# Start-up reordering in both phases: constants load with its own semaphore, DVE preparation moved into the pipeline, spare-row store moved to SP, and first-tile ordering in the expert phase

A Trainium2 kernel in raw Bass, reviewed for correctness before it was run.

## The reference

~~~python
import numpy as np
import jax
import jax.numpy as jnp
def _softmax(x, axis=-1):
    return jax.nn.softmax(x, axis=axis)
def _gelu(x):
    return jax.nn.gelu(x, approximate=True)
def _silu(x):
    return jax.nn.silu(x)
def _sigmoid(x):
    return jax.nn.sigmoid(x)
def _layernorm(x, axis=-1, eps=1e-05):
    m = jnp.mean(x, axis=axis, keepdims=True)
    v = jnp.var(x, axis=axis, keepdims=True)
    return (x - m) / jnp.sqrt(v + eps)
def _scatter_add(tgt, idx, src, axis=0):
    return tgt.at[idx].add(src)
def _segment_sum(src, seg, n):
    return jax.ops.segment_sum(src, seg, n)
kernel_name = 'mk_xattn_ffn_d1_seqx_r4_2f1d88'
def setup_inputs(seed: int=0):
    np.random.seed(seed)
    _w = jnp.asarray
    def _rec_inputs():
        import jax
        import jax.numpy as jnp
        _rk = jax.random.key(seed)
        x = -0.0002928 + 1 * jax.random.normal(jax.random.fold_in(_rk, 1), (32, 128, 256), jnp.float32)
        _lenS = 128 - jax.random.randint(jax.random.fold_in(_rk, 7), (32,), 0, max(1, 128 // 4) + 1, jnp.int32)
        _lenS2 = 128 - jax.random.randint(jax.random.fold_in(_rk, 8), (32,), 0, max(1, 128 // 4) + 1, jnp.int32)
        _ctx_1024P = jax.random.normal(jax.random.fold_in(_rk, 11), (32, 16, 256), jnp.float32)
        _ctx_1024c = jax.random.dirichlet(jax.random.fold_in(_rk, 511), 0.3 * jnp.ones((16,), jnp.float32), (32, 128))
        _ctx_1024t = jnp.einsum('bsk,bkd->bsd', _ctx_1024c, _ctx_1024P)
        _ctx_1024t = _ctx_1024t * jax.lax.rsqrt(jnp.mean(jnp.square(_ctx_1024t)) + 1e-12) * 0.953939
        ctx_1024 = -1.39393e-06 + 0.999914 * (_ctx_1024t + 0.3 * jax.random.normal(jax.random.fold_in(_rk, 611), (32, 128, 256), jnp.float32))
        return (x, ctx_1024)
    x, ctx_1024 = _rec_inputs()
    def _L0_xattn_setup():
        import jax, jax.numpy as jnp
        import numpy as np
        HEADS = 16
        key = jax.random.key(seed)
        k1, k2, k3, k4 = jax.random.split(key, 4)
        B, T, S, W = (2, 512, 512, 256)
        x = jax.random.normal(k1, (B, T, W), dtype=jnp.float32)
        cond_k = jax.random.normal(k2, (B, S, W), dtype=jnp.float32)
        cond_v = jax.random.normal(k3, (B, S, W), dtype=jnp.float32)
        w_proj = jax.random.normal(k4, (W, W), dtype=jnp.float32) * 0.02
        b_proj = jnp.zeros((W,), dtype=jnp.float32)
        return {'x': x, 'cond_k': cond_k, 'cond_v': cond_v, 'w_proj': w_proj, 'b_proj': b_proj}
    _L0_xattn_all = _L0_xattn_setup()
    _L0_xattn_in = {k: v for k, v in _L0_xattn_all.items() if k in ('w_proj', 'b_proj')}
    del _L0_xattn_all
    def _L0_ffn_setup():
        import jax, jax.numpy as jnp
        import numpy as np
        D_MODEL, D_FF, N_EXP = (256, 1024, 8)
        key = jax.random.key(seed)
        ks = jax.random.split(key, 8)
        s = lambda fan_in: 1.0 / np.sqrt(fan_in)
        x = jax.random.normal(ks[0], (4, 512, D_MODEL), dtype=jnp.float32)
        Wr = jax.random.uniform(ks[1], (N_EXP, D_MODEL), jnp.float32, -s(D_MODEL), s(D_MODEL))
        br = jax.random.uniform(ks[2], (N_EXP,), jnp.float32, -s(D_MODEL), s(D_MODEL))
        W1 = jax.random.uniform(ks[3], (N_EXP, D_FF, D_MODEL), jnp.float32, -s(D_MODEL), s(D_MODEL))
        b1 = jax.random.uniform(ks[4], (N_EXP, D_FF), jnp.float32, -s(D_MODEL), s(D_MODEL))
        W2 = jax.random.uniform(ks[5], (N_EXP, D_MODEL, D_FF), jnp.float32, -s(D_FF), s(D_FF))
        b2 = jax.random.uniform(ks[6], (N_EXP, D_MODEL), jnp.float32, -s(D_FF), s(D_FF))
        return {'x': x, 'Wr': Wr, 'br': br, 'W1': W1, 'b1': b1, 'W2': W2, 'b2': b2}
    _L0_ffn_all = _L0_ffn_setup()
    _L0_ffn_in = {k: v for k, v in _L0_ffn_all.items() if k in ('Wr', 'br', 'W1', 'b1', 'W2', 'b2')}
    del _L0_ffn_all
    return {'x': x, 'ctx_1024': ctx_1024, 'L0_xattn_w_proj': _L0_xattn_in['w_proj'], 'L0_xattn_b_proj': _L0_xattn_in['b_proj'], 'L0_ffn_Wr': _L0_ffn_in['Wr'], 'L0_ffn_br': _L0_ffn_in['br'], 'L0_ffn_W1': _L0_ffn_in['W1'], 'L0_ffn_b1': _L0_ffn_in['b1'], 'L0_ffn_W2': _L0_ffn_in['W2'], 'L0_ffn_b2': _L0_ffn_in['b2']}
def reference(x, ctx_1024, L0_xattn_w_proj, L0_xattn_b_proj, L0_ffn_Wr, L0_ffn_br, L0_ffn_W1, L0_ffn_b1, L0_ffn_W2, L0_ffn_b2):
    import jax
    import jax.numpy as jnp
    def _L0_xattn_ref(x, cond_k, cond_v, w_proj, b_proj):
        import jax, jax.numpy as jnp
        import numpy as np
        HEADS = 16
        B, T, W = x.shape
        S = cond_k.shape[1]
        H = HEADS
        d = W // H
        scale = 1.0 / jnp.sqrt(jnp.sqrt(jnp.float32(d)))
        q = x.reshape(B, T, H, d) * scale
        k = cond_k.reshape(B, S, H, d) * scale
        v = cond_v.reshape(B, S, H, d)
        scores = jnp.einsum('bthd,bshd->bhts', q, k)
        w = jax.nn.softmax(scores.astype(jnp.float32), axis=-1).astype(scores.dtype)
        out = jnp.einsum('bhts,bshd->bthd', w, v).reshape(B, T, W)
        return out @ w_proj.T + b_proj
    def _L0_ffn_ref(x, Wr, br, W1, b1, W2, b2):
        import jax, jax.numpy as jnp
        import numpy as np
        D_MODEL, D_FF, N_EXP = (256, 1024, 8)
        B, S, D = x.shape
        xf = x.reshape(-1, D)
        logits = xf @ Wr.T + br
        expert_idx = jnp.argmax(logits, axis=-1)
        h = jax.nn.relu(jnp.einsum('td,efd->etf', xf, W1) + b1[:, None, :])
        y = jnp.einsum('etf,edf->etd', h, W2) + b2[:, None, :]
        out = y[expert_idx, jnp.arange(xf.shape[0])]
        return out.reshape(B, S, D)
    x = x + _L0_xattn_ref(_layernorm(x, axis=-1), ctx_1024, ctx_1024, L0_xattn_w_proj, L0_xattn_b_proj)
    x = x + _L0_ffn_ref(_layernorm(x, axis=-1), L0_ffn_Wr, L0_ffn_br, L0_ffn_W1, L0_ffn_b1, L0_ffn_W2, L0_ffn_b2)
    return x
_drawn_inputs = setup_inputs
def setup_inputs(seed=0):
    import zlib
    import numpy as np
    out = dict(_drawn_inputs(seed))
    spreads = {'L0_xattn_b_proj': (0.0, 0.1)}
    factors = {'L0_ffn_b1': 4.106, 'L0_ffn_b2': 3.228}
    for name, (base, spread) in spreads.items():
        noise = np.random.default_rng([zlib.crc32(name.encode()), seed]).standard_normal(out[name].shape)
        drawn = base * np.exp(spread * noise) if base else spread * noise
        out[name] = jnp.asarray(drawn.astype(out[name].dtype))
    for name, factor in factors.items():
        out[name] = (out[name] * factor).astype(out[name].dtype)
    return out
~~~

## The kernel before

This version passed the check below.

Parts that the change does not touch are left out, as marked.

~~~python
from contextlib import ExitStack
import concourse.bass as bass
import numpy as np
from concourse import mybir
P = 128
D = 256
H = 16
DH = D // H
PAIRS = H // 2
NB = 32
TOK = NB * P
E = 8
F = 1024
KC = D // P
FC = F // P
TILES = TOK // P + E - 1
REGION = TOK + P
SPARE = E * REGION
ROW = D + 16
NOWHERE = 1.0e6
SCALE = 1.0 / DH ** 0.5
EPS = 1e-5
# ... lines 23 to 27 left out
ALU = mybir.AluOpType
ACT = mybir.ActivationFunctionType
AX = mybir.AxisListType
CONST_COLS = {}
CONST_WIDTH = 0
# ... lines 33 to 37 left out
RING = (("p0", 0), ("p1", 0), ("q_a", -1), ("q_b", -1), ("n", 3), ("p2", 0), ("p3", 0), ("o", 1))
UNROLL = 4
FIRST_A, LAST_A = -5, NB + 4
LOOP_A = (2, 7)
FIRST_F, LAST_F = -3, TILES + 1
LOOP_F = (1, 9)
def uses_before(step):
    return sum(1 for s in range(FIRST_A, step) for _, lag in RING if 0 <= s - lag < NB)
STEADY = uses_before(UNROLL * LOOP_A[0]) - len(RING) * UNROLL * LOOP_A[0]
class Step:
# ... lines 48 to 65 left out
    def bank(self, name):
        if self.fixed:
            return self.ring(name) % 2
        return (STEADY + [n for n, _ in RING].index(name)) % 2
def walk(engine, first, last, loop, count, body):
    for s in range(first, UNROLL * loop[0]):
        body(Step(s // UNROLL, s % UNROLL, count))
# ... lines 73 to 89 left out
def build(nc, x, ctx_rows, ctx_heads, w_proj_t, b_proj, wr_t, b_r, experts, b1_cols, b2, consts, out):
    routed = nc.dram_tensor("routed", (SPARE + P, ROW), F32).ap()
    x_rows = x.rearrange("b t d -> (b t) d")
    out_rows = out.rearrange("b t d -> (b t) d")
    with ExitStack() as ctx:
        def sb(name, shape, dt, where=None):
            return (where or ctx).enter_context(nc.sbuf_tensor(name, shape, dt))
        def sem(name):
            return ctx.enter_context(nc.semaphore(name))
        def sems(name):
            return [sem(f"{name}{i}") for i in range(2)]
        psum_s = [ctx.enter_context(nc.psum_tensor(f"scores{h}", [P, PAIRS, P], F32)) for h in range(2)]
        psum_r = [ctx.enter_context(nc.psum_tensor(f"transfer{i}", [P, 512], F32)) for i in range(2)]
        psum_m = [ctx.enter_context(nc.psum_tensor(f"sums{i}", [P, 512], F32)) for i in range(2)]
        cst = sb("cst", [P, CONST_WIDTH], F32)
        def const(name):
            a, b = CONST_COLS[name]
            return cst[:, a:b]
        ident = const("ident")
        before = sb("before", [P, P], BF16)
        ones_bf = sb("ones_bf", [P, P], BF16)
        b_proj_parts = sb("b_proj_parts", [P, D], BF16)
        w_proj_sb = sb("w_proj_sb", [P, KC, D], F32)
        wr_sb = sb("wr_sb", [P, KC, E], F32)
        b1_sb = sb("b1_sb", [P, E, FC], F32)
        w_sb = sb("w_sb", [P, 4 * E, F], F32)
        taken = sb("taken", [P, E], BF16)
        pad = sb("pad", [P, ROW], F32)
        pad_row = sb("pad_row", [P, E], I32)
        tile_row = sb("tile_row", [P, TILES], I32)
        tile_expert = sb("tile_expert", [P, TILES], I32)
        consts_in = sem("consts_in")
        consts_set = sem("consts_set")
        experts_in = sem("experts_in")
        spare_written = sem("spare_written")
        counted, plan, pads_placed, pads_out, tables = (
            sem("counted"), sem("plan"), sem("pads_placed"), sem("pads_out"), sem("tables"))
        x_in, row_out = ([sem(f"{n}{i}") for i in range(4)] for n in ("x_in", "row_out"))
        k_in, v_in, xr_in = sems("k_in"), sems("v_in"), sems("xr_in")
        stats1, root1, shift1, norm1 = sem("stats1"), sem("root1"), sem("shift1"), sem("norm1")
        q_lo = sem("q_lo")
        k_neg, k_split, k_ready = sem("k_neg"), sem("k_split"), sem("k_ready")
        scores_done = sems("scores_done")
        row_max = sem("row_max")
        shifted_done = sems("shifted_done")
        ring_full, ring_read = sem("ring_full"), sem("ring_read")
        pv_done, pv_read, back_done = sem("pv_done"), sem("pv_read"), sem("back_done")
        recip_done, o_done = sem("recip_done"), sem("o_done")
        proj_done, x2_done = sem("proj_done"), sem("x2_done")
        stats2, root2, shift2, norm2 = sem("stats2"), sem("root2"), sem("shift2"), sem("norm2")
        logits_done, logits_read = sem("logits_done"), sem("logits_read")
        choice, hot_done = sem("choice"), sem("hot_done")
        rank_done, taken_done, place, place_done = sem("rank_done"), sem("taken_done"), sem("place"), sem("place_done")
        number_set = sem("number_set")
        CHAIN = 3
        CONSTS_IN = 16 * 6
        CONSTS_SET = 7
        NUMBERS = 9
        SMALL = 384
        QUAD = 4
        a = ExitStack()
        with a:
            b_proj_sb = sb("b_proj_sb", [P, D], F32, a)
            b_r_sb = sb("b_r_sb", [P, E], F32, a)
            x_sb = [sb(f"x_sb{i}", [P, D], F32, a) for i in range(4)]
# ... lines 155 to 158 left out
            k_parts = [sb(f"k_parts{i}", [P, PAIRS, P], F32R, a) for i in range(2)]
            k_t = sb("k_t", [P, PAIRS, 2, P], F32R, a)
            shifted = [sb(f"shifted{i}", [P, PAIRS, P], F32, a) for i in range(2)]
            p_t = sb("p_t", [P, H, P], F32, a)
# ... lines 163 to 184 left out
            spot_i = [sb(f"spot_i{i}", [P, 1], U32, a) for i in range(4)]
            def pad_experts(queue, which):
                queue.wait_ge(pads_placed, 1)
                for e in which:
                    first = queue.value_load(pad_row[0:1, e:e + 1], min_val=0, max_val=SPARE)
                    queue.dma_start(routed[bass.ds(first, P), :], pad[:, :]).then_inc(pads_out, 16)
            block = a.enter_context(nc.Block())
            @block.sync
            def _(sp):
                sp.dma_start(cst[:, :], consts).then_inc(consts_in, 16)
                def step(s):
                    if s.has(-1, 1):
                        sp.wait_ge(scores_done[1], s.item(-1))
                    elif s.has(-1):
                        sp.wait_ge(consts_set, CONSTS_SET)
                    if s.has(-5):
                        p = s.side(-5, 4)
                        if s.fixed and s.has(-5, 4):
                            sp.wait_ge(norm1, s.item(-5) - 3)
                        sp.dma_start(x_sb[p][:, :], x_rows[bass.ds(s.item(-5) * P, P), :]).then_inc(x_in[p], 16)
                    if s.has(-1):
                        p = s.side(-1)
                        sp.wait_ge(k_split, s.item(-1) + 1)
                        for h in range(2):
                            sp.dma_start(k_t[64 * h:64 * h + 64, :, h, :].bitcast(F32), k_parts[p][64 * h:64 * h + 64, :, :].bitcast(F32)).then_inc(k_ready, 16)
                        if s.has(-1, 2):
                            sp.wait_ge(pv_done, s.item(-1) - 1)
                        sp.dma_start(v_one[p][:, :, :].rearrange("p h e -> p (h e)"), ctx_rows[bass.ds(s.item(-1) * P, P), :]).then_inc(v_in[p], 16)
                    if s.has(1):
                        p = s.side(1)
                        if s.has(1, 2):
                            sp.wait_ge(x2_done, s.item(1) - 1)
                        sp.dma_start(xr_sb[p][:, :], x_rows[bass.ds(s.item(1) * P, P), :]).then_inc(xr_in[p], 16)
                    if s.has(-4):
                        p = s.side(-4)
                        if s.has(-4, 2):
                            sp.wait_ge(k_split, s.item(-4) - 1)
                        for h in range(2):
                            sp.dma_start(k_raw[p][64 * h:64 * h + 64, :, :],
                                         spread(ctx_heads[bass.ds(s.item(-4), 1), h].rearrange("b d j s -> (b d) (j s)"), 0, 4)
                                         ).then_inc(k_in[p], 16)
                    if s.has(0):
                        sp.dma_start(w_sb[:, bass.ds(s.item(0), 1), :].rearrange("p c f -> p (c f)"),
                                     experts[bass.ds(s.item(0), 1)].rearrange("c p f -> (c p) f")).then_inc(experts_in, 16)
                walk(sp, FIRST_A, LAST_A, (LOOP_A[0], LOOP_A[1] - 1), NB, step)
                pad_experts(sp, range(0, E, 2))
            @block.gpsimd
            def _(pool):
                pool.memset(pad[:, :], 0.0).then_inc(number_set, 1)
                for p in range(4):
                    pool.memset(row[p][:, D:ROW], 0.0).then_inc(number_set, 1)
                pool.wait_ge(consts_in, CONSTS_IN)
                pool.wait_ge(number_set, 5)
                pool.memset(pad[:, D:D + 1], NOWHERE).then_inc(consts_set, 1)
                for p in range(4):
                    pool.tensor_scalar(row[p][:, D:D + 1], const("lane"), float((p - UNROLL) * P), None, ALU.add).then_inc(number_set, 1)
                def step(s):
                    if s.has(3):
                        p = s.side(3)
                        pool.wait_ge(stats2, CHAIN * (s.item(3) + 1))
                        if s.has(3, 2):
                            pool.wait_ge(norm2, s.item(3) - 1)
                        pool.tensor_tensor(rs2[p][:, :], ve2[p][:, :], const("power"), ALU.pow).then_inc(root2, 1)
                    if s.has(-3):
                        q = s.side(-3)
                        pool.wait_ge(stats1, CHAIN * (s.item(-3) + 1))
                        if s.has(-3, 2):
                            pool.wait_ge(norm1, s.item(-3) - 1)
                        pool.tensor_tensor(rs1[q][:, :], ve1[q][:, :], const("power"), ALU.pow).then_inc(root1, 1)
                    if s.has(3):
                        pool.wait_ge(root2, s.item(3) + 1)
                    if s.has(-3):
                        pool.wait_ge(root1, s.item(-3) + 1)
                    if s.has(3):
# ... lines 259 to 261 left out
                        else:
                            pool.wait_ge(number_set, 6 + r)
                        pool.tensor_tensor(row[r][:, D:D + 1], row[r][:, D:D + 1], const("round"), ALU.add).then_inc(number_set, 1)
                        pool.tensor_scalar(nm2[p][:, :], mv2[p][:, 0:1], rs2[p][:, 0:1], -1.0, ALU.mult, ALU.mult).then_inc(shift2, 1)
                    if s.has(-3):
                        pool.tensor_scalar(nm1[q][:, :], mv1[q][:, 0:1], rs1[q][:, 0:1], -1.0, ALU.mult, ALU.mult).then_inc(shift1, 1)
                    if s.has(-2):
                        p = s.side(-2)
# ... lines 270 to 272 left out
                    if s.has(-2):
# ... lines 274 to 277 left out
                        x_heads = xn[:, :].rearrange("p (h d) -> p h d", h=H)
                        pool.tensor_tensor(lo[0], x_heads, hi[0], ALU.subtract).then_inc(q_lo, 1)
                    if s.has(5):
                        pool.wait_ge(number_set, NUMBERS + s.item(5) + 1)
                        pool.wait_ge(place_done, s.item(5) + 1)
                    if s.has(-2):
                        pool.tensor_tensor(lo[1], x_heads, hi[1], ALU.subtract).then_inc(q_lo, 1)
                    if s.has(5):
                        r = s.side(5, 4)
                        pool.indirect_dma_start(
                            out=routed, out_offset=bass.IndirectOffsetOnAxis(ap=spot_i[r][:, 0:1], axis=0),
                            in_=row[r][:, :], in_offset=None).then_inc(row_out[r], 16)
                walk(pool, FIRST_A, LAST_A, LOOP_A, NB, step)
                for p in range(4):
                    pool.wait_ge(row_out[p], 16 * (NB // 4))
                pool.wait_ge(spare_written, 16)
            @block.scalar
            def _(act):
                act.dma_start(b_proj_sb[:, :], spread(b_proj, 0, P)).then_inc(consts_in, 16)
                act.dma_start(w_proj_sb[:, :, :], w_proj_t.rearrange("(c p) n -> p c n", p=P)).then_inc(consts_in, 16)
                act.dma_start(wr_sb[:, :, :], wr_t.rearrange("(c p) n -> p c n", p=P)).then_inc(consts_in, 16)
                act.dma_start(b_r_sb[:, :], spread(b_r, 0, P)).then_inc(consts_in, 16)
                act.dma_start(b1_sb[:, :, :], b1_cols).then_inc(consts_in, 16)
                act.wait_ge(consts_set, CONSTS_SET)
                act.dma_start(routed[SPARE:SPARE + P, :], pad[:, :]).then_inc(spare_written, 16)
                def read_ring(s, name, out, func, scale=1.0):
                    n = s.ring(name)
                    act.wait_ge(ring_full, n + 1)
                    src = psum_r[s.bank(name)][:, 0:out.free_size()]
                    if len(out.shape) == 3:
                        src = src.rearrange("p (c t) -> p c t", c=out.shape[1])
                    act.activation(out, src, func, scale=scale).then_inc(ring_read, 1)
                def step(s):
                    if s.has(3):
# ... lines 312 to 314 left out
                    if s.has(1):
                        act.wait_ge(pv_done, s.item(1) + 1)
                        act.activation(pv_t[:, :, :], psum_m[0][:, :].rearrange("p (g t) -> p g t", t=P), ACT.Copy).then_inc(pv_read, 1)
                    if s.has(0):
                        for n in range(2):
# ... lines 320 to 341 left out
                    if s.has(-3):
                        p = s.side(-3)
                        act.wait_ge(k_in[p], 32 * (s.turn(-3) + 1))
                        if s.has(-3, 2):
                            act.wait_ge(k_ready, 32 * (s.item(-3) - 1))
                        act.activation(k_parts[p][:, :, :], k_raw[p][:, :, :], ACT.Copy, scale=const("minus_hi")).then_inc(k_neg, 1)
                walk(act, FIRST_A, LAST_A, LOOP_A, NB, step)
                pad_experts(act, range(1, E, 2))
            @block.tensor
            def _(pe):
                pe.wait_ge(consts_in, CONSTS_IN)
                pe.wait_ge(consts_set, CONSTS_SET)
                def transposes(s, name, parts):
                    n = s.ring(name)
                    if not s.fixed or n >= 2:
                        pe.wait_ge(ring_read, n - 1)
                    for c, part in enumerate(parts):
                        last = pe.transpose(psum_r[s.bank(name)][:, P * c:P * c + P], part, ident)
                    last.then_inc(ring_full, 1)
                def scores(s, half):
                    for j in range(PAIRS // 2):
                        pair = PAIRS // 2 * half + j
                        last = pe.matmul(psum_s[half][:, 2 * j:2 * j + 2, :], q_t[:, pair, :], k_t[:, pair, :, :],
                                         start=True, stop=True)
                    last.then_inc(scores_done[half], 1)
                def weigh(side, half):
                    for h in range(half * PAIRS, half * PAIRS + PAIRS):
# ... lines 369 to 372 left out
                def step(s):
                    small = psum_m[1][:, SMALL:SMALL + 2 * E]
                    if s.has(2):
                        pe.wait_ge(ring_read, s.ring("o", 1) + 1)
                        pe.matmul(psum_m[1][:, 0:D], ones_bf[:, :], b_proj_parts[:, :], start=True, stop=False)
                        for c in range(KC):
                            last = pe.matmul(psum_m[1][:, 0:D], o_t[:, c, :], w_proj_sb[:, c, :], start=False, stop=(c == KC - 1))
                        last.then_inc(proj_done, 1)
                    if s.has(1):
                        pe.wait_ge(ring_read, s.ring("p3", 1) + 1)
# ... lines 383 to 392 left out
                    if s.has(1):
# ... lines 394 to 398 left out
                        for g in range(H // QUAD):
                            last = pe.transpose(psum_m[1][:, P * g:P * g + P], pv_t[:, g, :], ident)
                        last.then_inc(back_done, 1)
                    if s.has(0):
                        pe.wait_ge(ring_read, s.ring("p1") + 1)
# ... lines 404 to 422 left out
                    if s.has(4):
                        b = s.item(4)
                        pe.wait_ge(hot_done, b + 1)
                        pe.matmul(small[:, 0:E], before[:, :], hot[s.side(4)][:, :], start=True, stop=False)
                        pe.matmul(small[:, 0:E], ones_bf[:, :], taken[:, :], start=False, stop=True).then_inc(rank_done, 1)
                    if s.has(3):
                        pe.wait_ge(ring_read, s.ring("n") + 1)
                        if s.has(3, 1) and not s.has(1):
                            pe.wait_ge(logits_read, s.item(3))
                        for c in range(KC):
                            last = pe.matmul(small[:, E:2 * E], x2n_t[:, c, :], wr_sb[:, c, :], start=(c == 0), stop=(c == KC - 1))
                        last.then_inc(logits_done, 1)
                walk(pe, FIRST_A, LAST_A, LOOP_A, NB, step)
                pe.wait_ge(taken_done, NB)
                pe.matmul(psum_m[0][:, 0:E], ones_bf[:, :], taken[:, :], start=True, stop=True).then_inc(counted, 1)
            @block.vector
            def _(dve):
                dve.memset(k_t[:, :, :, :].bitcast(F32), 0.0).then_inc(consts_set, 1)
                dve.memset(psum_m[0][:, :], 0.0).then_inc(consts_set, 1)
                dve.memset(ones_bf[:, :], 1.0).then_inc(consts_set, 1)
                dve.wait_ge(consts_in, CONSTS_IN)
                dve.tensor_copy(before[:, :], const("before")).then_inc(consts_set, 1)
                dve.tensor_copy(taken[:, :], const("taken_first")).then_inc(consts_set, 1)
                split, rest, kept = sem("split"), o_sb[:, :, :].rearrange("p h d -> p (h d)"), xr_sb[1][:, :]
                dve.tensor_copy(b_proj_parts[:, :], b_proj_sb[:, :]).then_inc(split, 1)
                dve.wait_ge(split, 1)
                dve.tensor_tensor(rest, b_proj_sb[:, :], b_proj_parts[:, :], ALU.subtract).then_inc(split, 1)
                dve.tensor_scalar(kept, b_proj_parts[:, :], const("part0"), None, ALU.mult).then_inc(split, 1)
                dve.wait_ge(split, 3)
                dve.tensor_copy(b_proj_parts[:, :], rest).then_inc(split, 1)
                dve.wait_ge(split, 4)
                dve.scalar_tensor_tensor(out=kept, in0=b_proj_parts[:, :], scalar=const("part1"), in1=kept,
                                         op0=ALU.mult, op1=ALU.add).then_inc(split, 1)
                dve.tensor_tensor(rest, rest, b_proj_parts[:, :], ALU.subtract).then_inc(split, 1)
                dve.wait_ge(split, 6)
                dve.scalar_tensor_tensor(out=kept, in0=rest, scalar=const("part2"), in1=kept,
                                         op0=ALU.mult, op1=ALU.add).then_inc(split, 1)
                dve.wait_ge(split, 7)
                dve.tensor_copy(b_proj_parts[:, :], kept).then_inc(consts_set, 1)
                dve.wait_ge(consts_set, CONSTS_SET)
                def largest(s, half):
                    b = s.item(0)
                    dve.wait_ge(scores_done[half], b + 1)
                    dve.tensor_reduce(smax[:, 8 * half:8 * half + 8], psum_s[half][:, :, :], AX.X, ALU.max).then_inc(row_max, 1)
                def shift(s, half):
                    b = s.item(0)
                    dve.wait_ge(row_max, 2 * b + half + 1)
                    dve.tensor_tensor(shifted[half][:, :, :], psum_s[half][:, :, :],
                                      repeat_last(smax[:, 8 * half:8 * half + 8], P), ALU.subtract).then_inc(shifted_done[half], 1)
                def step(s):
                    small = psum_m[1][:, SMALL:SMALL + 2 * E]
                    n0, n1, n2, n4, n5, nw = (s.has(lag) for lag in (0, 1, 2, 4, 5, -4))
                    b1_, b2_, b4, b5, bw = (s.item(lag) for lag in (1, 2, 4, 5, -4))
                    if n0:
                        largest(s, 0)
                    if nw:
                        dve.wait_ge(x_in[s.side(-4, 4)], 16 * (s.turn(-4, 4) + 1))
                        if s.has(-4, 1) and not s.has(0, 1):
                            dve.wait_ge(stats1, CHAIN * bw)
                        dve.bn_stats(st1[:, :], x_sb[s.side(-4, 4)][:, :]).then_inc(stats1, 1)
                    if n0:
                        shift(s, 0)
                    if nw:
                        dve.wait_ge(stats1, CHAIN * bw + 1)
                        if s.has(-4, 2):
                            dve.wait_ge(shift1, bw - 1)
# ... lines 489 to 492 left out
                    if n2:
# ... lines 494 to 496 left out
                        if s.has(2, 4):
                            dve.wait_ge(row_out[r2], 16 * s.turn(2, 4))
                        dve.tensor_tensor(row[r2][:, 0:D], psum_m[1][:, 0:D], xr_sb[s.side(2)][:, :], ALU.add).then_inc(x2_done, 1)
                    if n4:
                        dve.wait_ge(logits_done, b4 + 1)
# ... lines 502 to 508 left out
                    if n4:
                        if s.has(4, 1) and not n0:
                            dve.wait_ge(hot_done, b4)
                        dve.tensor_tensor(logits[:, :], small[:, E:2 * E], b_r_sb[:, :], ALU.add).then_inc(logits_read, 1)
                    if n4:
                        dve.wait_ge(logits_read, b4 + 1)
# ... lines 515 to 518 left out
                    if n5:
                        dve.tensor_tensor(taken[:, :], taken[:, :], h5, ALU.add).then_inc(taken_done, 1)
                    if n4:
                        dve.max(top[:, :], logits[:, :]).then_inc(choice, 1)
                        dve.wait_ge(choice, 3 * b4 + 1)
                    if n5:
                        if not n4:
                            dve.wait_ge(place, b5 + 1)
                        dve.tensor_scalar(spot_i[s.side(5, 4)][:, :], spot_f[:, :], float(E // 2 * REGION), None, ALU.add).then_inc(place_done, 1)
                    if n4:
                        dve.max_index(top_at[:, :], top[:, :], logits[:, :]).then_inc(choice, 1)
                    if n2:
                        if not n4:
                            dve.wait_ge(stats2, CHAIN * b2_ + 1)
                        if s.has(2, 2) and not nw:
                            dve.wait_ge(shift2, b2_ - 1)
# ... lines 535 to 539 left out
                    if n4:
                        dve.wait_ge(choice, 3 * b4 + 3)
                        dve.tensor_scalar(hot[s.side(4)][:, :], const("expert"), top_f[:, 0:1], None, ALU.is_equal).then_inc(hot_done, 1)
                    if n0:
                        shift(s, 1)
# ... lines 545 to 548 left out
                    if n2:
                        if not n4:
                            dve.wait_ge(stats2, CHAIN * b2_ + 2)
                        dve.tensor_scalar(ve2[s.side(2)][:, :], mv2[s.side(2)][:, 1:2], EPS, None, ALU.add).then_inc(stats2, 1)
                    if nw:
                        if not n4:
                            dve.wait_ge(stats1, CHAIN * bw + 2)
                        dve.tensor_scalar(ve1[s.side(-4)][:, :], mv1[s.side(-4)][:, 1:2], EPS, None, ALU.add).then_inc(stats1, 1)
                    if n1:
                        dve.wait_ge(recip_done, b1_ + 1)
                        dve.tensor_tensor(o_sb[:, :, :], sums[:, :, 0:DH], repeat_last(recip[:, :], DH), ALU.mult).then_inc(o_done, 1)
                walk(dve, FIRST_A, LAST_A, LOOP_A, NB, step)
                at = [0]
# ... lines 562 to 592 left out
                then(dve.tensor_tensor(row_k[:, :], row_g[:, :], row_h[:, :], ALU.add))
                dve.tensor_scalar(tile_row[:, :], row_k[:, :], float(SPARE), None, ALU.min).then_inc(tables, 1)
                dve.tensor_scalar(tile_expert[:, :], expert_f[:, :], float(E - 1), None, ALU.min).then_inc(tables, 1)
        with ExitStack() as f:
            b2_sb = sb("b2_sb", [P, E, D], F32, f)
# ... lines 598 to 617 left out
            @block.sync
            def _(sp):
                sp.wait_ge(pads_out, 16 * E)
                sp.wait_ge(tables, 2)
                def step(s):
                    if s.has(-3):
                        p = s.side(-3, 4)
                        row = sp.value_load(tile_row[0:1, bass.ds(s.item(-3), 1)], min_val=0, max_val=SPARE)
                        if s.has(-3, 4):
                            sp.wait_ge(t_kept, 2 * (s.item(-3) - 3))
                        sp.dma_start(t_in[p][:, :], routed[bass.ds(row, P), :]).then_inc(t_loaded[p], 16)
                        if s.fixed and s.item(-3) == 1:
                            sp.dma_start(b2_sb[:, :, :].rearrange("p e d -> p (e d)"), spread(b2, 0, P)).then_inc(b2_in, 16)
                walk(sp, FIRST_F, LAST_F, LOOP_F, TILES, step)
            @block.gpsimd
            def _(pool):
                def step(s):
                    if s.has(2):
                        pool.wait_ge(y_read, 2 * (s.item(2) + 1))
                    if s.has(-2):
                        pool.wait_ge(t_ln, (CHAIN + 1) * s.item(-2) + CHAIN)
                        pool.tensor_tensor(rs[:, :], ve[:, :], const("power"), ALU.pow).then_inc(t_root, 1)
                    if s.has(2):
                        p = s.side(2)
                        pool.indirect_dma_start(
                            out=out_rows, out_offset=bass.IndirectOffsetOnAxis(ap=t_id[p][:, 0:1], axis=0),
                            in_=t_out[p][:, :], in_offset=None, bounds_check=TOK - 1, oob_is_err=False).then_inc(t_done[p], 16)
                walk(pool, FIRST_F, LAST_F, LOOP_F, TILES, step)
                for p in range(2):
                    pool.wait_ge(t_done[p], 16 * ((TILES + 1 - p) // 2))
            @block.scalar
            def _(act):
                def step(s):
                    if s.has(-1):
                        p = s.side(-1)
                        act.wait_ge(t_turned, s.item(-1) + 1)
                        if s.has(-1, 2):
                            act.wait_ge(hid_done, 2 * (s.item(-1) - 1))
                        act.activation(t_nt[p][:, :, :], psum_r[p][:, 0:D].rearrange("p (c t) -> p c t", c=KC), ACT.Copy).then_inc(t_turned_read, 1)
                    if s.has(0):
                        p = s.side(0)
# ... lines 659 to 661 left out
                        for c in range(FC):
                            if c % 4 == 0:
                                act.wait_ge(hid_done, 2 * s.item(0) + c // 4 + 1)
                            act.activation(hid[p][:, c, :], psum_s[p][:, c, :], ACT.Relu, bias=b1_now[p][:, c:c + 1]).then_inc(hid_read, 1)
                walk(act, FIRST_F, LAST_F, LOOP_F, TILES, step)
            @block.tensor
            def _(pe):
                pe.wait_ge(tables, 2)
                pe.wait_ge(experts_in, 16 * NB)
                def step(s):
                    if s.has(-1):
                        b, p = s.item(-1), s.side(-1)
                        pe.wait_ge(t_ln, (CHAIN + 1) * (b + 1))
                        if s.has(-1, 2):
                            pe.wait_ge(t_turned_read, b - 1)
                        for c in range(KC):
                            last = pe.transpose(psum_r[p][:, P * c:P * c + P], t_n[p][:, P * c:P * c + P], ident)
                        last.then_inc(t_turned, 1)
                    if s.has(1):
                        b, p = s.item(1), s.side(1)
                        e = pe.value_load(tile_expert[0:1, bass.ds(b, 1)], min_val=0, max_val=E - 1)
                        if s.has(1, 2):
                            pe.wait_ge(y_read, 2 * (b - 1))
                        for c in range(FC):
                            if c % 4 == 0:
                                pe.wait_ge(hid_read, FC * b + c + 4)
                            w2 = w_sb[:, bass.ds(4 * e + 2 + c // 4, 1), D * (c % 4):D * (c % 4 + 1)].rearrange("p a d -> p (a d)")
                            last = pe.matmul(psum_m[p][:, 0:D], hid[p][:, c, :], w2, start=(c == 0), stop=(c == FC - 1))
                        last.then_inc(y_done, 1)
                    if s.has(0):
                        b, p = s.item(0), s.side(0)
                        pe.wait_ge(t_turned_read, b + 1)
                        pe.wait_ge(w1_set, b + 1)
                        if s.has(0, 2):
                            pe.wait_ge(hid_read, FC * (b - 1))
                        for c in range(FC):
                            for k in range(KC):
                                last = pe.matmul(psum_s[p][:, c, :], w_now[p][:, k, P * c:P * c + P], t_nt[p][:, k, :],
                                                 start=(k == 0), stop=(k == KC - 1))
                            if c % 4 == 3:
                                last.then_inc(hid_done, 1)
                walk(pe, FIRST_F, LAST_F, LOOP_F, TILES, step)
            @block.vector
            def _(dve):
                dve.wait_ge(tables, 2)
                dve.wait_ge(experts_in, 16 * NB)
                def step(s):
                    if s.has(-2):
                        b, p, p4 = s.item(-2), s.side(-2), s.side(-2, 4)
                        base = (CHAIN + 1) * b
                        dve.wait_ge(t_loaded[p4], 16 * (s.turn(-2, 4) + 1))
                        if s.has(-2, 1):
                            dve.wait_ge(t_ln, base)
                        dve.bn_stats(st[:, :], t_in[p4][:, 0:D]).then_inc(t_ln, 1)
                        dve.wait_ge(t_ln, base + 1)
                    if s.has(-1):
                        q = s.side(-1)
                        e = dve.value_load(tile_expert[0:1, bass.ds(s.item(-1), 1)], min_val=0, max_val=E - 1)
                        if s.has(-1, 2):
                            dve.wait_ge(hid_done, 2 * (s.item(-1) - 1))
                        dve.tensor_copy(w_now[q][:, :, :], w_sb[:, bass.ds(4 * e, 2), :]).then_inc(w1_set, 1)
                    if s.has(-2):
                        dve.bn_aggr(mv[:, :], st[:, :]).then_inc(t_ln, 1)
                        dve.wait_ge(t_ln, base + 2)
                        dve.tensor_scalar(ve[:, :], mv[:, 1:2], EPS, None, ALU.add).then_inc(t_ln, 1)
                    if s.has(0):
                        r, r4 = s.side(0), s.side(0, 4)
                        e0 = dve.value_load(tile_expert[0:1, bass.ds(s.item(0), 1)], min_val=0, max_val=E - 1)
                        if s.has(0, 2):
                            dve.wait_ge(y_read, 2 * (s.item(0) - 1))
                        elif s.item(0) == 0:
                            dve.wait_ge(b2_in, 16)
                        dve.tensor_tensor(t_res[r][:, 0:D], t_in[r4][:, 0:D], b2_sb[:, bass.ds(e0, 1), :].rearrange("p a d -> p (a d)"),
                                          ALU.add).then_inc(t_kept, 1)
                        dve.tensor_copy(t_res[r][:, D:D + 1], t_in[r4][:, D:D + 1]).then_inc(t_kept, 1)
                    if s.has(-2):
                        dve.wait_ge(t_root, b + 1)
                        if s.has(-2, 2):
                            dve.wait_ge(t_turned, b - 1)
                        dve.tensor_scalar(t_n[p][:, :], t_in[p4][:, 0:D], mv[:, 0:1], rs[:, 0:1], ALU.subtract, ALU.mult).then_inc(t_ln, 1)
                    if s.has(1):
                        q = s.side(1)
# ... lines 744 to 746 left out
                        dve.wait_ge(t_kept, 2 * (s.item(1) + 1))
                        dve.tensor_tensor(t_out[q][:, :], psum_m[q][:, 0:D], t_res[q][:, 0:D], ALU.add).then_inc(y_read, 1)
                        dve.tensor_copy(t_id[q][:, :], t_res[q][:, D:D + 1]).then_inc(y_read, 1)
                    if s.has(-1):
                        if s.has(-1, 2):
                            dve.wait_ge(hid_read, FC * (s.item(-1) - 1))
                        dve.tensor_copy(b1_now[s.side(-1)][:, :], b1_sb[:, bass.ds(e, 1), :].rearrange("p a c -> p (a c)")).then_inc(b1_set, 1)
                walk(dve, FIRST_F, LAST_F, LOOP_F, TILES, step)
def constants():
# ... lines 756 to 777 left out
def kernel(x, ctx_1024, L0_xattn_w_proj, L0_xattn_b_proj, L0_ffn_Wr, L0_ffn_br, L0_ffn_W1, L0_ffn_b1, L0_ffn_W2, L0_ffn_b2):
# ... lines 779 to 801 left out
    args = [nc.dram_tensor(k, v.shape, mybir.dt.from_np(v.dtype), kind="ExternalInput").ap() for k, v in arrays.items()]
    out = nc.dram_tensor("out", (NB, P, D), F32, kind="ExternalOutput").ap()
# ... lines 804 to 807 left out
~~~

## The change

The change shortens the fill of both pipelines. The first x tile is loaded before the constants, which get their own semaphore `cst_in`, so GpSimd and ScalarE no longer wait for the weights. VectorE computes the first LayerNorm statistics before it runs `prepare()`, and the spare-row store moves from ScalarE's start to the end of SP's walk. In the expert phase, VectorE copies the first tile's W1 before its loop, and at step 0 TensorE runs the first layer of tile 0 before it transposes tile 1.

~~~diff
--- before.py
+++ after.py
@@ -117,8 +117,9 @@
         pad = sb("pad", [P, ROW], F32)
         pad_row = sb("pad_row", [P, E], I32)
         tile_row = sb("tile_row", [P, TILES], I32)
         tile_expert = sb("tile_expert", [P, TILES], I32)
+        cst_in = sem("cst_in")
         consts_in = sem("consts_in")
         consts_set = sem("consts_set")
         experts_in = sem("experts_in")
         spare_written = sem("spare_written")
@@ -141,9 +142,9 @@
         choice, hot_done = sem("choice"), sem("hot_done")
         rank_done, taken_done, place, place_done = sem("rank_done"), sem("taken_done"), sem("place"), sem("place_done")
         number_set = sem("number_set")
         CHAIN = 3
-        CONSTS_IN = 16 * 6
+        CONSTS_IN = 16 * 5
         CONSTS_SET = 7
         NUMBERS = 9
         SMALL = 384
         QUAD = 4
@@ -190,9 +191,8 @@
                     queue.dma_start(routed[bass.ds(first, P), :], pad[:, :]).then_inc(pads_out, 16)
             block = a.enter_context(nc.Block())
             @block.sync
             def _(sp):
-                sp.dma_start(cst[:, :], consts).then_inc(consts_in, 16)
                 def step(s):
                     if s.has(-1, 1):
                         sp.wait_ge(scores_done[1], s.item(-1))
                     elif s.has(-1):
@@ -201,8 +201,10 @@
                         p = s.side(-5, 4)
                         if s.fixed and s.has(-5, 4):
                             sp.wait_ge(norm1, s.item(-5) - 3)
                         sp.dma_start(x_sb[p][:, :], x_rows[bass.ds(s.item(-5) * P, P), :]).then_inc(x_in[p], 16)
+                        if s.fixed and s.item(-5) == 0:
+                            sp.dma_start(cst[:, :], consts).then_inc(cst_in, 16)
                     if s.has(-1):
                         p = s.side(-1)
                         sp.wait_ge(k_split, s.item(-1) + 1)
                         for h in range(2):
@@ -226,15 +228,16 @@
                     if s.has(0):
                         sp.dma_start(w_sb[:, bass.ds(s.item(0), 1), :].rearrange("p c f -> p (c f)"),
                                      experts[bass.ds(s.item(0), 1)].rearrange("c p f -> (c p) f")).then_inc(experts_in, 16)
                 walk(sp, FIRST_A, LAST_A, (LOOP_A[0], LOOP_A[1] - 1), NB, step)
+                sp.dma_start(routed[SPARE:SPARE + P, :], pad[:, :]).then_inc(spare_written, 16)
                 pad_experts(sp, range(0, E, 2))
             @block.gpsimd
             def _(pool):
                 pool.memset(pad[:, :], 0.0).then_inc(number_set, 1)
                 for p in range(4):
                     pool.memset(row[p][:, D:ROW], 0.0).then_inc(number_set, 1)
-                pool.wait_ge(consts_in, CONSTS_IN)
+                pool.wait_ge(cst_in, 16)
                 pool.wait_ge(number_set, 5)
                 pool.memset(pad[:, D:D + 1], NOWHERE).then_inc(consts_set, 1)
                 for p in range(4):
                     pool.tensor_scalar(row[p][:, D:D + 1], const("lane"), float((p - UNROLL) * P), None, ALU.add).then_inc(number_set, 1)
@@ -297,10 +300,9 @@
                 act.dma_start(w_proj_sb[:, :, :], w_proj_t.rearrange("(c p) n -> p c n", p=P)).then_inc(consts_in, 16)
                 act.dma_start(wr_sb[:, :, :], wr_t.rearrange("(c p) n -> p c n", p=P)).then_inc(consts_in, 16)
                 act.dma_start(b_r_sb[:, :], spread(b_r, 0, P)).then_inc(consts_in, 16)
                 act.dma_start(b1_sb[:, :, :], b1_cols).then_inc(consts_in, 16)
-                act.wait_ge(consts_set, CONSTS_SET)
-                act.dma_start(routed[SPARE:SPARE + P, :], pad[:, :]).then_inc(spare_written, 16)
+                act.wait_ge(cst_in, 16)
                 def read_ring(s, name, out, func, scale=1.0):
                     n = s.ring(name)
                     act.wait_ge(ring_full, n + 1)
                     src = psum_r[s.bank(name)][:, 0:out.free_size()]
@@ -348,8 +350,9 @@
                 walk(act, FIRST_A, LAST_A, LOOP_A, NB, step)
                 pad_experts(act, range(1, E, 2))
             @block.tensor
             def _(pe):
+                pe.wait_ge(cst_in, 16)
                 pe.wait_ge(consts_in, CONSTS_IN)
                 pe.wait_ge(consts_set, CONSTS_SET)
                 def transposes(s, name, parts):
                     n = s.ring(name)
@@ -436,31 +439,32 @@
                 pe.wait_ge(taken_done, NB)
                 pe.matmul(psum_m[0][:, 0:E], ones_bf[:, :], taken[:, :], start=True, stop=True).then_inc(counted, 1)
             @block.vector
             def _(dve):
-                dve.memset(k_t[:, :, :, :].bitcast(F32), 0.0).then_inc(consts_set, 1)
-                dve.memset(psum_m[0][:, :], 0.0).then_inc(consts_set, 1)
-                dve.memset(ones_bf[:, :], 1.0).then_inc(consts_set, 1)
-                dve.wait_ge(consts_in, CONSTS_IN)
-                dve.tensor_copy(before[:, :], const("before")).then_inc(consts_set, 1)
-                dve.tensor_copy(taken[:, :], const("taken_first")).then_inc(consts_set, 1)
-                split, rest, kept = sem("split"), o_sb[:, :, :].rearrange("p h d -> p (h d)"), xr_sb[1][:, :]
-                dve.tensor_copy(b_proj_parts[:, :], b_proj_sb[:, :]).then_inc(split, 1)
-                dve.wait_ge(split, 1)
-                dve.tensor_tensor(rest, b_proj_sb[:, :], b_proj_parts[:, :], ALU.subtract).then_inc(split, 1)
-                dve.tensor_scalar(kept, b_proj_parts[:, :], const("part0"), None, ALU.mult).then_inc(split, 1)
-                dve.wait_ge(split, 3)
-                dve.tensor_copy(b_proj_parts[:, :], rest).then_inc(split, 1)
-                dve.wait_ge(split, 4)
-                dve.scalar_tensor_tensor(out=kept, in0=b_proj_parts[:, :], scalar=const("part1"), in1=kept,
-                                         op0=ALU.mult, op1=ALU.add).then_inc(split, 1)
-                dve.tensor_tensor(rest, rest, b_proj_parts[:, :], ALU.subtract).then_inc(split, 1)
-                dve.wait_ge(split, 6)
-                dve.scalar_tensor_tensor(out=kept, in0=rest, scalar=const("part2"), in1=kept,
-                                         op0=ALU.mult, op1=ALU.add).then_inc(split, 1)
-                dve.wait_ge(split, 7)
-                dve.tensor_copy(b_proj_parts[:, :], kept).then_inc(consts_set, 1)
-                dve.wait_ge(consts_set, CONSTS_SET)
+                def prepare():
+                    dve.memset(k_t[:, :, :, :].bitcast(F32), 0.0).then_inc(consts_set, 1)
+                    dve.memset(psum_m[0][:, :], 0.0).then_inc(consts_set, 1)
+                    dve.memset(ones_bf[:, :], 1.0).then_inc(consts_set, 1)
+                    dve.wait_ge(cst_in, 16)
+                    dve.tensor_copy(before[:, :], const("before")).then_inc(consts_set, 1)
+                    dve.tensor_copy(taken[:, :], const("taken_first")).then_inc(consts_set, 1)
+                    dve.wait_ge(consts_in, CONSTS_IN)
+                    split, rest, kept = sem("split"), o_sb[:, :, :].rearrange("p h d -> p (h d)"), xr_sb[1][:, :]
+                    dve.tensor_copy(b_proj_parts[:, :], b_proj_sb[:, :]).then_inc(split, 1)
+                    dve.wait_ge(split, 1)
+                    dve.tensor_tensor(rest, b_proj_sb[:, :], b_proj_parts[:, :], ALU.subtract).then_inc(split, 1)
+                    dve.tensor_scalar(kept, b_proj_parts[:, :], const("part0"), None, ALU.mult).then_inc(split, 1)
+                    dve.wait_ge(split, 3)
+                    dve.tensor_copy(b_proj_parts[:, :], rest).then_inc(split, 1)
+                    dve.wait_ge(split, 4)
+                    dve.scalar_tensor_tensor(out=kept, in0=b_proj_parts[:, :], scalar=const("part1"), in1=kept,
+                                             op0=ALU.mult, op1=ALU.add).then_inc(split, 1)
+                    dve.tensor_tensor(rest, rest, b_proj_parts[:, :], ALU.subtract).then_inc(split, 1)
+                    dve.wait_ge(split, 6)
+                    dve.scalar_tensor_tensor(out=kept, in0=rest, scalar=const("part2"), in1=kept,
+                                             op0=ALU.mult, op1=ALU.add).then_inc(split, 1)
+                    dve.wait_ge(split, 7)
+                    dve.tensor_copy(b_proj_parts[:, :], kept).then_inc(consts_set, 1)
                 def largest(s, half):
                     b = s.item(0)
                     dve.wait_ge(scores_done[half], b + 1)
                     dve.tensor_reduce(smax[:, 8 * half:8 * half + 8], psum_s[half][:, :, :], AX.X, ALU.max).then_inc(row_max, 1)
@@ -469,8 +473,10 @@
                     dve.wait_ge(row_max, 2 * b + half + 1)
                     dve.tensor_tensor(shifted[half][:, :, :], psum_s[half][:, :, :],
                                       repeat_last(smax[:, 8 * half:8 * half + 8], P), ALU.subtract).then_inc(shifted_done[half], 1)
                 def step(s):
+                    if s.fixed and s.number == -3:
+                        prepare()
                     small = psum_m[1][:, SMALL:SMALL + 2 * E]
                     n0, n1, n2, n4, n5, nw = (s.has(lag) for lag in (0, 1, 2, 4, 5, -4))
                     b1_, b2_, b4, b5, bw = (s.item(lag) for lag in (1, 2, 4, 5, -4))
                     if n0:
@@ -667,17 +673,19 @@
             @block.tensor
             def _(pe):
                 pe.wait_ge(tables, 2)
                 pe.wait_ge(experts_in, 16 * NB)
-                def step(s):
-                    if s.has(-1):
-                        b, p = s.item(-1), s.side(-1)
-                        pe.wait_ge(t_ln, (CHAIN + 1) * (b + 1))
-                        if s.has(-1, 2):
-                            pe.wait_ge(t_turned_read, b - 1)
-                        for c in range(KC):
-                            last = pe.transpose(psum_r[p][:, P * c:P * c + P], t_n[p][:, P * c:P * c + P], ident)
-                        last.then_inc(t_turned, 1)
+                def turn_next(s):
+                    b, p = s.item(-1), s.side(-1)
+                    pe.wait_ge(t_ln, (CHAIN + 1) * (b + 1))
+                    if s.has(-1, 2):
+                        pe.wait_ge(t_turned_read, b - 1)
+                    for c in range(KC):
+                        last = pe.transpose(psum_r[p][:, P * c:P * c + P], t_n[p][:, P * c:P * c + P], ident)
+                    last.then_inc(t_turned, 1)
+                def step(s):
+                    if s.has(-1) and (s.has(1) or not s.has(0)):
+                        turn_next(s)
                     if s.has(1):
                         b, p = s.item(1), s.side(1)
                         e = pe.value_load(tile_expert[0:1, bass.ds(b, 1)], min_val=0, max_val=E - 1)
                         if s.has(1, 2):
@@ -699,13 +707,23 @@
                                 last = pe.matmul(psum_s[p][:, c, :], w_now[p][:, k, P * c:P * c + P], t_nt[p][:, k, :],
                                                  start=(k == 0), stop=(k == KC - 1))
                             if c % 4 == 3:
                                 last.then_inc(hid_done, 1)
+                    if s.has(-1) and s.has(0) and not s.has(1):
+                        turn_next(s)
                 walk(pe, FIRST_F, LAST_F, LOOP_F, TILES, step)
             @block.vector
             def _(dve):
                 dve.wait_ge(tables, 2)
                 dve.wait_ge(experts_in, 16 * NB)
+                def first_layer(s):
+                    q = s.side(-1)
+                    e = dve.value_load(tile_expert[0:1, bass.ds(s.item(-1), 1)], min_val=0, max_val=E - 1)
+                    if s.has(-1, 2):
+                        dve.wait_ge(hid_done, 2 * (s.item(-1) - 1))
+                    dve.tensor_copy(w_now[q][:, :, :], w_sb[:, bass.ds(4 * e, 2), :]).then_inc(w1_set, 1)
+                    return e
+                ahead = first_layer(Step(-1, UNROLL - 1, TILES))
                 def step(s):
                     if s.has(-2):
                         b, p, p4 = s.item(-2), s.side(-2), s.side(-2, 4)
                         base = (CHAIN + 1) * b
@@ -714,13 +732,9 @@
                             dve.wait_ge(t_ln, base)
                         dve.bn_stats(st[:, :], t_in[p4][:, 0:D]).then_inc(t_ln, 1)
                         dve.wait_ge(t_ln, base + 1)
                     if s.has(-1):
-                        q = s.side(-1)
-                        e = dve.value_load(tile_expert[0:1, bass.ds(s.item(-1), 1)], min_val=0, max_val=E - 1)
-                        if s.has(-1, 2):
-                            dve.wait_ge(hid_done, 2 * (s.item(-1) - 1))
-                        dve.tensor_copy(w_now[q][:, :, :], w_sb[:, bass.ds(4 * e, 2), :]).then_inc(w1_set, 1)
+                        e = ahead if s.fixed and s.item(-1) == 0 else first_layer(s)
                     if s.has(-2):
                         dve.bn_aggr(mv[:, :], st[:, :]).then_inc(t_ln, 1)
                         dve.wait_ge(t_ln, base + 2)
                         dve.tensor_scalar(ve[:, :], mv[:, 1:2], EPS, None, ALU.add).then_inc(t_ln, 1)
~~~

## The check

The check is the build for the chip, then a run in the instruction-level simulator with its race detector on. The run must end, and the outputs must be finite and agree with the reference within bounds. The ways it can end:

A. it passes
B. a data race: two accesses to the same memory (SBUF, PSUM or DRAM) that nothing orders, a PSUM bank conflict among them
C. a semaphore race: a wait that different increments can meet, or an increment or clear that is not ordered with a wait and can change what the wait sees
D. deadlock or hang: instructions wait on each other for ever, whether the build finds the cycle, the simulator stops, or the run times out
E. NaN or inf turns up in an output or on the way
F. wrong values: finite, but they differ from the reference by more than the check allows
G. a read of memory that was never written or still holds another tile's data, or an access out of bounds
H. the build refuses the kernel: no space, an operand or instruction that the hardware rules do not allow, or a check of the builder such as low-precision accumulation
I. the chip stops the program with an error

## The review, before the run

**Constants.** `cst` has one writer, the SP DMA issued where `s.fixed and s.item(-5) == 0`, which is step -5 only. Its readers on Pool, ACT and PE follow `wait_ge(cst_in, 16)`. On DVE the wait is in `prepare()`, before `before` and `taken` are copied. The shown DVE work of step -4 (`bn_stats` on x 0, `ve1` with the immediate `EPS`) uses no constant. `st1`, `mv1` and `ve1` are not touched by `prepare()`.

**Counts.** ACT issues five loads on `consts_in`, so `CONSTS_IN = 16 * 5` is exact. `b_proj_sb` and `b_r_sb` are read on DVE after that wait, and PE keeps the same wait for `w_proj_sb` and `wr_sb`. `b1_sb` is read by DVE in the second phase, also after it. `consts_set` gets one increment from Pool's `pad` column and six from DVE (`k_t`, `psum_m[0]`, `ones_bf`, `before`, `taken`, `b_proj_parts`). That is 7.

**Removed waits on `consts_set`.** SP still waits for 7 at step -1, before its first write to `k_t` and before `xr_sb[1]`, which `prepare()` borrows, is loaded at step 2. PE waits for 7 before any matmul, so the zeroed `psum_m[0]` is ordered. In the lines shown, ACT's early work is `k_neg` into `k_parts`, which needs `k_in` and `cst`; its ring reads need `ring_full` from PE. DVE meets PE through `scores_done` at step 0, so its later uses of `o_sb` and `taken` come after `prepare()`. Inside `prepare()` the `split` chain 1, 3, 4, 6, 7 is unchanged.

**Deadlock at the start.** `prepare()` needs only SP's step -5 load and ACT's opening loads. ACT issues its five loads before it waits on `cst_in`. DVE's step -4 needs only x 0. SP's step -2 wait `k_split >= 1` rests on k 0, ACT's `k_neg` and `cst`, and behind Pool's `stats1` wait also on DVE's step -3 with `prepare()`. Its producer is in unshown code, but nothing `prepare()` needs comes later than SP's step -5. No cycle.

**Spare rows.** `pad` is finished by Pool before `consts_set` reaches 7, and SP has waited for 7 long before the store. Pool still waits for `spare_written` 16 at its end, before the second block reads `routed`. The store precedes `pad_experts`, and `pads_placed` has no visible dependence on it. The pad ranges end at or below `SPARE`, since each region holds `TOK + P` rows. The old ACT store was equally unordered against pads and scatters, so no new overlap appears.

**TensorE, expert phase.** `turn_next` moves only where `has(-1)` and `has(0)` hold but `has(1)` does not, which is step 0. The first layer of tile 0 needs `t_turned_read >= 1` (ACT step -1) and `w1_set >= 1`. ACT at step 0 waits for `t_turned >= 2`, which PE now supplies after that layer; the layer needs nothing from ACT's step 0. DVE's step 1 waits `t_turned >= 2` and `hid_done >= 2`, and PE's step 0 satisfies both. Tile 1's transpose needs `t_ln >= 8`, reached at DVE's step -1. Every tile is turned once.

**VectorE, expert phase.** `Step(-1, UNROLL - 1, TILES)` is what `walk` builds for step -1, so its item is 0. `first_layer` increments `w1_set` once, and step -1 takes `ahead` instead of doing it again. No other DVE `value_load` comes between `ahead` and its use for `b1_now`. `w_now[0]` is written after `experts_in` and `tables`, and its next write, for tile 2, waits `hid_done >= 2`.

**Numerics and shapes.** Every operation keeps its operands.

**Least trust.** `s.number == -3` relies on an attribute of `Step` whose definition is not shown. `prepare()` must be traced exactly once, which holds if `number` is four times the first argument plus the second. If it were never traced, `consts_set` would stop at 1 and everything would hang.

Chances: A 0.89, B 0.03, C 0.01, D 0.03, E 0.005, F 0.01, G 0.01, H 0.01, I 0.005.

Forecast: A

## The result

The version passed the check.

## Which parts matter

Each of these was run through the same check:

- the change without its part at lines 230 to 302 (from `pad_experts(sp, range(0, E, 2))`) of the kernel before: failed with a data race ("RaceCondition: Single-core race (core 0) / READ(cst) without proper synchronization with prior op WRITE(cst) that updates cst_in to 16, but this READ only waited on cst_in >= 0. The prior op is SDMA packets on HWDGE queue of SP (qSPDynamicHW) engines 0,1,2,3,4,5,6,7,8,9,10,11,12,13,14,15 (#1 on engine 0). / Prior Instruction I-53 :  SP DMACopy out=[dt.float32@cst_set:[[405, 128], [1, 405]]] in=[dt.float32@in_consts_set:[[405, 128], [1, 405]]] queue=qSPDynamicHW mode=Copy oob_is_err=True cce_op=AluOpType.bypass single_packet=False ant_dge_precooked=True  ")

## Why

**Constants (`cst`).** One SP load writes it, now under `.then_inc(cst_in, 16)`, and five ACT loads remain on `consts_in`, so `CONSTS_IN = 16 * 5` is exact. `consts_in` therefore no longer says anything about `cst`, and each engine must get the order some other way.

- Pool, ACT and PE take it from `wait_ge(cst_in, 16)`. DVE waits inside `prepare()` before it copies `before` and `taken`.
- The run without the change's part at lines 230 to 302 decides this point. It ends in a data race: a `READ(cst)` that "only waited on cst_in >= 0".
- In that run Pool keeps `pool.wait_ge(consts_in, CONSTS_IN)`, now met by ACT's five loads alone, and then reads `const("lane")`. ACT keeps its wait on `consts_set`, which follows DVE's wait on `cst_in`.
- By the code the reader is Pool; the printed message does not name it.

A separate semaphore is also what allows an early wait. The Trainium skill's DMA page says DMAs in flight on one semaphore can fill each other's counts. A wait for 16 on the old shared `consts_in` could have passed before `cst` landed (not run).

**`consts_set`.** Pool adds one and `prepare()` adds six, so 7 means all of them. SP waits for it at step -1, before it writes `k_t` and before the step 2 load of item 1 into `xr_sb[1]`, which `prepare()` borrows. PE waits for it before any matmul, so `scores_done` carries the order back to DVE, whose own final wait was dropped. A `prepare()` that was never traced would leave the count at 1 and hang SP and PE (not run).

**No cycle at the start.** SP issues the `cst` load in step -5, ahead of its waits on `consts_set` and `k_split`. ACT issues its five loads before it waits on `cst_in`. DVE's step -4 statistics need only x 0. So the loads that `prepare()` waits for are issued with no wait ahead of them.

**Spare rows.** `pad` is complete once `consts_set` is 7, and SP passed that wait long before the store. Pool still waits for `spare_written` 16 at the end of the first phase. The second block is opened in lines left out.

**TensorE, expert phase.**

- At step -1 `s.has(0)` is false, so `turn_next` runs first. At step 0 it runs last, and from step 1 `s.has(1)` puts it first again. Each tile is turned once.
- At step 0 ACT waits for `t_turned` 2, and PE supplies that after tile 0's first layer. That layer needs `t_turned_read` 1 and `w1_set` 1, which come from ACT's step -1 and from DVE before its walk, so the two do not wait on each other.
- Guards that both fired would raise `t_turned` too far, and ACT could read `psum_r` early (not run).

**VectorE, expert phase.**

- `Step(-1, UNROLL - 1, TILES)` stands for 4·(-1)+3 = -1, so its item is 0, and step -1 uses `ahead` instead of calling `first_layer` again.
- A second call would put `w1_set` one ahead, so PE could read `w_now` for a tile not yet copied (not run).
- In the lines shown, steps -3 to -1 do not rewrite the register of `ahead`, so `ahead` is still valid for `b1_now`.

**Not settled.** Only one part was left out in a run. Whether PE's wait on `cst_in` is needed is open; `consts_set` already follows DVE's wait. Moving the store was not tested by itself, and no run shows a gain in time.

## On a chip

The pass leaves open whether the new start-up order saves time, and how the loads finish relative to one another on real DMA engines. By the code each engine that reads `cst` has its own wait for the full 16 on `cst_in`, and by the DMA page of the Trainium skill only the full count means the data has landed, so completion order should not matter. No chip run is shown.

## The review in hindsight

The forecast of A was right. The deciding step was the first two paragraphs: listing the readers of `cst` engine by engine and finding a `cst_in` wait ahead of each, then recounting `CONSTS_IN` as five loads. The run with a part left out fails exactly there, on a `cst` read with no wait on `cst_in`.

The review also worked through the waits that were removed, not only those added. It found DVE's lost `consts_set` wait replaced by the path through PE and `scores_done`. It named `s.number == -3` as the place of least trust because `Step` is left out, and gave the consequence that follows from the code: a count stuck at 1 (not run).

It did not say that PE's `cst_in` wait is already implied by `consts_set`. That is an omission, not an error.

## What to carry to other kernels

When one load leaves a shared semaphore, lower the total and then list every engine that reads its data: a wait on the old semaphore still passes but, where the loads left on it are on another queue as here, no longer covers that load. The run with a part left out turned that into a data race on `cst`. For a load that must be waited on before its companions, use its own semaphore, since by the Trainium skill's DMA page only a full count shows that data has landed, and DMAs sharing one can fill it for each other.
